# A change to a kernel

A Trainium2 kernel in raw Bass. Each change is traced through the code before it is run; then its result is given, and at the end why.

## The inputs

From the reference program:

~~~python
kernel_name = 'mk_conv_attn_hybrid_d2_conv_nchw128_r4_58730a'
~~~

The reference program's inputs, by name, type and shape:

~~~text
x: float32 [8, 32, 16, 16]
L0_conv_w_dw: float32 [16, 1, 5, 5]
L0_conv_ln_w: float32 [16]
L0_conv_w_off: float32 [3, 16]
L0_conv_wq: float32 [32, 32]
L0_conv_wk: float32 [32, 32]
L0_conv_wv: float32 [32, 32]
L0_conv_wo: float32 [32, 32]
L0_conv_rpe: float32 [4, 31, 31]
L1_ffn_gate_w: float32 [16, 32]
L1_ffn_gate_b: float32 [16]
L1_ffn_weight1: float32 [16, 33, 128]
L1_ffn_weight2: float32 [16, 129, 32]
~~~

## The kernel

This version passes the check below. Parts that the changes do not touch are left out, as marked.

~~~python
from contextlib import ExitStack
import numpy as np
import concourse.bass as bass
from concourse import mybir
F32 = mybir.dt.float32
BF16 = mybir.dt.bfloat16
U32 = mybir.dt.uint32
ALU = mybir.AluOpType
ACT = mybir.ActivationFunctionType
AX = mybir.AxisListType
P = 128
B, C = 8, 32
IMG = 16
M = IMG * IMG
NHALF = M // P
G = 2
GC = C // G
HG = 2
DH = C // (G * HG)
KS, STRIDE, PAD = 5, 4, 2
PADIMG = IMG + 2 * PAD
NK = IMG // STRIDE
N = NK * NK
RPE = 2 * IMG - 1
RPAD = RPE + 1
MAXSHIFT = 4
WIN = IMG + 1 + MAXSHIFT
NE, HID = 16, 128
E4 = P // C
EQ = NE // E4
TOPK = 8
NT = 2
B4 = B // NT
EPS = 1e-5
BUSY = {
    "xn_ready": 45, "off_ready": 22, "off_blk_ready": 28, "w_smp_ready": 20, "xs_ready": 8,
    "d_prob_ready": 12, "prob_copied": 3, "t1_ready": 20, "t1_copied": 7, "t2_ready": 12,
    "picked_ready": 16, "pooled_ready": 9, "hidden_ready": 3, "out2_ready": 15,
}
QK_SCALE = float(DH) ** -0.5
OFFSET = 1.0 / NK * 0.5 * (IMG - 1)
SCORE_BOUND = float(C)
TAKEN = -3e38
SHUT = 2.0 ** 40
def columns(*widths):
    places, at = {}, 0
    for name, width in widths:
        places[name] = (at, at + width)
        at += width
    return places, at
CONST_COLS, NCONST = columns(
    ("same_b", B), ("eps", 1), ("bound", 1), ("head", HG), ("ref_x", 1), ("at_row", 4), ("at_pixel", 3),
    ("points", 2 * N),
    ("ident", P), ("center", P), ("avg", P),
    ("same_b4", NT * B), ("minus_b4", B4), ("row_b", B), ("row_slot", E4), ("frac_x", IMG), ("steps", MAXSHIFT),
    ("shut", P), ("center_c", P))
CONST_CUTS = (0, CONST_COLS["ident"][0], CONST_COLS["same_b4"][0], CONST_COLS["shut"][0], NCONST)
WEIGHT_COLS, NWEIGHT = columns(
    ("wq", G * C), ("dw", KS * KS), ("ln_w", 1), ("w_off", 3), ("wkvo", 3 * G * C), ("rpe", G * HG * RPAD),
    ("gate_w", NE), ("gate_b", 1), ("bias1", NE), ("bias2", C))
WEIGHT_CUT = WEIGHT_COLS["wkvo"][0]
def table_columns():
    half = 0.5 * (IMG - 1)
    at = half * ((0.5 / IMG * 2 - 1) - ((np.arange(NK) + 0.5) / NK * 2 - 1)) + IMG - 1
    least = np.floor(at - OFFSET).astype(int)
    assert (np.floor(at + OFFSET) - least).max() <= MAXSHIFT
    return least.tolist(), at - least
def shape_constants():
    c = np.zeros((P, NCONST), np.float32)
    def put(name, a):
        lo, hi = CONST_COLS[name]
        c[:, lo:hi] = np.broadcast_to(np.asarray(a, np.float64).reshape(len(a), -1), (P, hi - lo))
    p = np.arange(P)
    avg = (p[:, None] // GC == p[None, :] // GC) / GC
    put("avg", avg)
# ... lines 76 to 84 left out
    ref_y, ref_x = np.repeat(ref, NK), np.tile(ref, NK)
# ... lines 86 to 99 left out
def build(nc, x_in, consts_in, weights_in, w1_in, w2_in, out):
    with ExitStack() as ctx:
        def sb(name, shape, dt=F32):
            return ctx.enter_context(nc.sbuf_tensor(name, shape, dt))
        def sem(name):
            return ctx.enter_context(nc.semaphore(name))
        ps = ctx.enter_context(nc.psum_tensor("ps", [P, 8 * 512], F32))
        def bank(n, cols=512):
            return ps[:, 512 * n:512 * n + cols]
# ... lines 109 to 113 left out
        def const(name):
            lo, hi = CONST_COLS[name]
            return cst[:, lo:hi]
        def weight(name):
            lo, hi = WEIGHT_COLS[name]
            return wts[:, lo:hi]
# ... lines 120 to 142 left out
        off_blk = sb("off_blk", [P, G, B, N])
        warm = sb("warm", [P, 8])
        zeros = sb("zeros", [P, P], BF16)
        th = sb("th", [P, 2, G * B * N])
        half_tanh = sb("half_tanh", [P, G * B * N])
# ... lines 148 to 152 left out
        w_smp = sb("w_smp", [P, NHALF, G * B * N])
        xs = sb("xs", [P, G, B * N])
        kv = sb("kv", [P, 2, G, NT, HG, B4 * N])
        vo = sb("vo", [P, G, NT, B4 * C])
        back_to_n = sb("back_to_n", [P, P])
        txh = sb("txh", [P, G])
        tx = sb("tx", [P, G])
        over = sb("over", [P, G, MAXSHIFT])
        odd_over = sb("odd_over", [P, G])
        odd = sb("odd", [P, G])
        pairs = sb("pairs", [P, G, MAXSHIFT // 2])
        whole = sb("whole", [P, G])
        frac = sb("frac", [P, G])
        dist = sb("dist", [P, G, IMG])
        tap_next = sb("tap_next", [P, G, IMG])
        tap_prev = sb("tap_prev", [P, G, IMG])
        tap_both = sb("tap_both", [P, G, IMG])
        tap_here = sb("tap_here", [P, G, IMG])
        win = sb("win", [P, IMG * HG, IMG + 1])
        here = sb("here", [P, G, HG, IMG, IMG])
        left = sb("left", [P, G, HG, IMG, IMG])
        right = sb("right", [P, G, HG, IMG, IMG])
        d_max = sb("d_max", [P, NHALF, 32])
        d_sub = sb("d_sub", [P, NHALF, 32, N])
        d_exp = sb("d_exp", [P, NHALF, 32, N])
        d_sum = sb("d_sum", [P, NHALF, 32])
        d_rec = sb("d_rec", [P, NHALF, 32])
        d_prob = sb("d_prob", [P, NHALF, 32, N])
        prob_t = sb("prob_t", [P, NHALF, G, NT, P])
        x_nat = sb("x_nat", [P, NT, M])
        wo_sum = sb("wo_sum", [P, G])
        wo_c = sb("wo_c", [P, G, C])
        woblk_c = sb("woblk_c", [P, G, B, C])
        vo_c = sb("vo_c", [P, G, NT, B4 * C])
        x2 = sb("x2", [P, NHALF, B, C])
        ln_c = sb("ln_c", [P, 2, NHALF, B, C])
        ln_sq = sb("ln_sq", [P, NHALF, B, C + 1])
        ln_ss = sb("ln_ss", [P, 2, NHALF, B])
        ln_std = sb("ln_std", [P, 2, NHALF, B])
        ln_rstd = sb("ln_rstd", [P, 2, NHALF, B])
        c_scaled = sb("c_scaled", [P, NHALF, B, C])
        u_sq = sb("u_sq", [P, NHALF, B, C + 1])
        t1 = sb("t1", [P, NHALF, B, C])
        t1_t = sb("t1_t", [P, NT, M])
        e_tok = sb("e_tok", [P, B, NHALF, M])
        e_sum = sb("e_sum", [P, B, NHALF])
        e_rec = sb("e_rec", [P, B, NHALF])
        ot = sb("ot", [P, NT, M])
        o_n = sb("o_n", [P, NHALF, B, C])
        t2 = sb("t2", [P, NHALF, B, C])
        t2_t = sb("t2_t", [P, NT, M])
        logits = sb("logits", [P, M])
        g_low = sb("g_low", [P, 1])
        g_exp = sb("g_exp", [P, M])
        g_sum = sb("g_sum", [P, 1])
        g_rec = sb("g_rec", [P, 1])
        chosen = sb("chosen", [P, M])
        top = sb("top", [P, TOPK])
        rest = sb("rest", [P, M])
        picked = sb("picked", [P, M])
        picked_t = sb("picked_t", [P, NHALF, P])
        pooled = sb("pooled", [P, EQ, E4, B])
        hidden = sb("hidden", [P, NE, B])
        own = sb("own", [P, E4, C])
        out2 = sb("out2", [P, C])
        out2_blk = sb("out2_blk", [P, B, C])
        y_sb = sb("y_sb", [P, NT, M])
        xnt_ps = bank(0).rearrange("p (h g c) -> p h g c", h=NHALF, g=G)
        off_ps = [bank(n, G * B * N) for n in (0, 1, 4)]
        row_ps = [ps[:, 1024 * g:1024 * g + 1024].rearrange("p (r c) -> p r c", c=RPAD) for g in range(G)]
        pt_ps = ps[:, 0:1024].rearrange("p (h g t m) -> p h g t m", h=NHALF, g=G, t=NT)
        t1t_ps = [bank(t, M) for t in range(NT)]
        ot_ps = [bank(t, M) for t in range(NT)]
        y_ps = [bank(t, M) for t in range(NT)]
        qpad_ps = [bank(2 + g, PADIMG * PADIMG).rearrange("p (y x) -> p y x", y=PADIMG) for g in range(G)]
        q_ps = [qpad_ps[g][:, PAD:PAD + IMG, PAD:PAD + IMG] for g in range(G)]
        att_ps = [bank(2 + h, B * C) for h in range(NHALF)]
# ... lines 230 to 244 left out
        s_banks = [(2, 3), (6, 7), (2, 3), (4, 5)]
        first_banks = [(2, 3), (4, 5)]
        def banks(pair, cols):
            return ps[:, 512 * pair[0]:512 * pair[0] + 1024].rearrange("p (b q) -> p b q", b=2)[:, :, 0:cols]
        x_loaded = [sem(f"x_loaded{g}") for g in range(G)]
        const_loaded = [sem(f"const_loaded{n}") for n in range(4)]
        weights_loaded = [sem(f"weights_loaded{n}") for n in range(2)]
        w1_loaded, w2_loaded = sem("w1_loaded"), sem("w2_loaded")
        stored = sem("stored")
        dve_step, pool_step, act_step = sem("dve_step"), sem("pool_step"), sem("act_step")
        gn_var_ready, gn_std_ready, xn_ready = sem("gn_var_ready"), sem("gn_std_ready"), sem("xn_ready")
        wq_ready, wkvo_ready, gate_blk_ready = sem("wq_ready"), sem("wkvo_ready"), sem("gate_blk_ready")
        back_to_n_ready = sem("back_to_n_ready")
        rpe_blk_ready, qpad_zeroed = sem("rpe_blk_ready"), sem("qpad_zeroed")
        pooled_zeroed, zeros_set = sem("pooled_zeroed"), sem("zeros_set")
        q_done, q_copied = sem("q_done"), sem("q_copied")
        xn_turned, xn_tok_copied, x_nat_loaded = sem("xn_turned"), sem("xn_tok_copied"), sem("x_nat_loaded")
        wo_c_ready, eps_set = sem("wo_c_ready"), sem("eps_set")
        off_ready = sem("off_ready")
        centered, squared, var_done = sem("centered"), sem("squared"), sem("var_done")
        off_std_ready, off_n_ready = sem("off_std_ready"), sem("off_n_ready")
        off_blk_ready, off_done = sem("off_blk_ready"), sem("off_done")
        tanh_ready, txh_ready, half_tanh_ready = sem("tanh_ready"), sem("txh_ready"), sem("half_tanh_ready")
        points_ready, a_rel_ready = sem("points_ready"), sem("a_rel_ready")
        a_smp_ready = sem("a_smp_ready")
        w_smp_ready = sem("w_smp_ready")
        hat_rel_ready, masks_ready, taps_ready = sem("hat_rel_ready"), sem("masks_ready"), sem("taps_ready")
        sampled, xs_ready = sem("sampled"), sem("xs_ready")
        k_done, v_done, k_ready, v_ready = sem("k_done"), sem("v_done"), sem("k_ready"), sem("v_ready")
        vo_done, vo_copied = sem("vo_done"), sem("vo_copied")
        rows_done, win_copied = sem("rows_done"), sem("win_copied")
        shifts_done, left_edge_zeroed = sem("shifts_done"), sem("left_edge_zeroed")
        hat_smp_ready = sem("hat_smp_ready")
        part_ready = [sem(f"part_ready{g}") for g in range(G)]
        logits_done, d_sub_ready = sem("logits_done"), sem("d_sub_ready")
        d_exp_ready, d_rec_ready = sem("d_exp_ready"), sem("d_rec_ready")
        d_prob_ready = [sem(f"d_prob_ready{h}") for h in range(NHALF)]
        prob_turned, prob_copied, att_done = sem("prob_turned"), sem("prob_copied"), sem("att_done")
        ln_c_ready, ln_sq_ready, ln_ss_ready, ln_std_ready = (
            sem("ln_c_ready"), sem("ln_sq_ready"), sem("ln_ss_ready"), sem("ln_std_ready"))
        t1_ready, t1_turned = sem("t1_ready"), sem("t1_turned")
        t1_copied = [sem(f"t1_copied{t}") for t in range(NT)]
        scores_done, exp_ready, e_sum_ready = sem("scores_done"), sem("exp_ready"), sem("e_sum_ready")
        c_scaled_ready, e_rec_ready = sem("c_scaled_ready"), sem("e_rec_ready")
        ot_done, ot_copied, o_turned, x2_ready = sem("ot_done"), sem("ot_copied"), sem("o_turned"), sem("x2_ready")
        t2_ready, t2_turned, g_done = sem("t2_ready"), sem("t2_turned"), sem("g_done")
        t2_copied = [sem(f"t2_copied{t}") for t in range(NT)]
        logits_copied, g_low_ready, g_exp_ready = sem("logits_copied"), sem("g_low_ready"), sem("g_exp_ready")
        picked_ready, picked_turned, picked_copied = sem("picked_ready"), sem("picked_turned"), sem("picked_copied")
        pooled_done, pooled_ready, hidden_done = sem("pooled_done"), sem("pooled_ready"), sem("hidden_done")
        hidden_ready = sem("hidden_ready")
        out2_done, out2_ready = sem("out2_done"), sem("out2_ready")
        y_done, y_ready = sem("y_done"), sem("y_ready")
        def conv_view(g, i):
            rows = qpad_ps[g][:, STRIDE * i:STRIDE * i + KS, :]
            return bass.AP(tensor=rows.tensor, offset=rows.offset,
                           ap=[list(rows.ap[0]), [STRIDE, NK], [PADIMG, KS], [1, KS]])
        block = ctx.enter_context(nc.Block())
        def tap(engine, product, g, window, shift, weights, x0=0):
            return engine.tensor_tensor(
                product[:, g, :, :, x0:], window[:, :, x0 + shift:IMG + shift].rearrange("p (y h) x -> p h y x", h=HG),
                weights[:, g, x0:].unsqueeze(1).unsqueeze(1).to_broadcast([P, HG, IMG, IMG - x0]), ALU.mult)
        def by_denominator(engine, h):
            return engine.tensor_tensor(d_prob[:, h], d_exp[:, h], d_rec[:, h].unsqueeze(2).to_broadcast([P, 32, N]),
                                        ALU.mult)
        def scale_by_sum(engine, t):
            batches = slice(B4 * t, B4 * t + B4)
            return engine.tensor_tensor(
                c_scaled[:, :, batches], ln_c[:, 0, :, batches],
                e_sum[:, batches].rearrange("p b h -> p h b").unsqueeze(3).to_broadcast([P, NHALF, B4, C]), ALU.mult)
        @block.sync
        def _(sp):
            def load_const(n):
                cols = slice(CONST_CUTS[n], CONST_CUTS[n + 1])
                sp.dma_start(cst[:, cols], consts_in[:, cols]).then_inc(const_loaded[n], 16)
            sp.dma_start(x_sb[:, 0, :], x_in[0]).then_inc(x_loaded[0], 16)
            load_const(0)
            load_const(1)
# ... lines 323 to 334 left out
        def _(pool):
            steps = [0]
            def link(ins):
                steps[0] += 1
                ins.then_inc(pool_step, 1)
                pool.wait_ge(pool_step, steps[0])
# ... lines 341 to 343 left out
            def blocks(dst, src, n_groups, width):
                return nc.gpsimd.tensor_tensor(
                    dst, src.unsqueeze(2).to_broadcast([P, n_groups, B, width]),
                    same_b.unsqueeze(1).unsqueeze(3).to_broadcast([P, n_groups, B, width]), ALU.mult)
# ... lines 348 to 379 left out
            link(nc.gpsimd.tensor_tensor(whole[:, :], pairs[:, :, 0], pairs[:, :, 1], ALU.add))
            link(nc.gpsimd.tensor_tensor(frac[:, :], tx[:, :], whole[:, :], ALU.subtract))
            link(nc.gpsimd.tensor_tensor(dist[:, :, :], frac[:, :].unsqueeze(2).to_broadcast([P, G, IMG]),
                                         const("frac_x").unsqueeze(1).to_broadcast([P, G, IMG]), ALU.subtract))
            nc.gpsimd.tensor_scalar(tap_next[:, :, :], dist[:, :, :], 0.0, None, ALU.max)
            link(nc.gpsimd.tensor_scalar(tap_prev[:, :, :], dist[:, :, :], -1.0, 0.0, ALU.mult, ALU.max))
            pool.wait_ge(hat_smp_ready, 1)
            for h in range(NHALF):
                nc.gpsimd.tensor_tensor(w_smp[:, h], hat_smp[:, h], hat_smp[:, 2], ALU.mult).then_inc(w_smp_ready, 1)
            link(nc.gpsimd.tensor_tensor(tap_both[:, :, :], tap_next[:, :, :], tap_prev[:, :, :], ALU.add))
            nc.gpsimd.tensor_scalar(tap_here[:, :, :], tap_both[:, :, :], -1.0, 1.0, ALU.mult,
                                    ALU.add).then_inc(taps_ready, 1)
            pool.wait_ge(win_copied, 1)
            pool.wait_ge(taps_ready, 1)
            tap(nc.gpsimd, left, 0, win, -1, tap_prev, 1).then_inc(part_ready[0], 1)
            tap(nc.gpsimd, right, 0, win, 1, tap_next).then_inc(part_ready[0], 1)
            tap(nc.gpsimd, here, 0, win, 0, tap_here).then_inc(part_ready[0], 1)
            pool.wait_ge(wo_c_ready, 1)
            for g in range(G):
                blocks(woblk_c[:, g].unsqueeze(1), wo_c[:, g].unsqueeze(1), 1, C).then_inc(wkvo_ready, 1)
            pool.wait_ge(d_rec_ready, 1)
            by_denominator(nc.gpsimd, 0).then_inc(d_prob_ready[0], 1)
            pool.wait_ge(ln_c_ready, NHALF)
            pool.wait_ge(e_sum_ready, NHALF + 1)
            scale_by_sum(nc.gpsimd, 0).then_inc(c_scaled_ready, 1)
            pool.wait_ge(e_rec_ready, 1)
            for h in range(NHALF):
                last = nc.gpsimd.tensor_tensor(
                    o_n[:, h], ln_c[:, 1, h],
                    e_rec[:, :, h].unsqueeze(2).to_broadcast([P, B, C]), ALU.mult)
            link(last)
            for h in range(NHALF):
                nc.gpsimd.tensor_tensor(x2[:, h], o_n[:, h], ln_c[:, 0, h], ALU.subtract).then_inc(x2_ready, 1)
        @block.scalar
        def _(act):
            act.dma_start(x_sb[:, 1, :], x_in[1]).then_inc(x_loaded[1], 16)
            act.dma_start(wts[:, 0:WEIGHT_CUT], weights_in[:, 0:WEIGHT_CUT]).then_inc(weights_loaded[0], 16)
            warmed = [0]
            def load_table(func):
                n = warmed[0]
                warmed[0] += 1
                nc.scalar.activation(warm[:, n:n + 1], zeros[:, 0:1], func)
            act.wait_ge(zeros_set, 1)
            load_table(ACT.Sqrt)
            act.dma_start(w2_sb[:, :, :], w2_in[:, 0:HID, :].rearrange("e h o -> h e o")).then_inc(w2_loaded, 16)
            act.wait_ge(const_loaded[0], 16)
            act.wait_ge(gn_var_ready, 1)
            nc.scalar.activation(gn_std[:, :], meanvar[:, :, 1], ACT.Sqrt, bias=const("eps")).then_inc(gn_std_ready, 1)
            def copy_q(g):
                act.wait_ge(off_ready, g + 1)
                nc.scalar.activation(q_sb[:, g].rearrange("p (y x) -> p y x", y=IMG), q_ps[g],
                                     ACT.Copy).then_inc(q_copied, 1)
            act.wait_ge(xn_turned, 1)
            nc.scalar.activation(xn_tok[:, :, :, :], xnt_ps, ACT.Copy, scale=0.5).then_inc(xn_tok_copied, 1)
            copy_q(0)
            act.wait_ge(centered, 1)
            nc.scalar.activation(off_sq[:, :], cen_ps, ACT.Square).then_inc(squared, 1)
            act.wait_ge(var_done, 1)
            nc.scalar.activation(off_std[:, :], var_ps, ACT.Sqrt, bias=const("eps")).then_inc(off_std_ready, 1)
            load_table(ACT.Gelu)
            act.wait_ge(off_n_ready, 1)
            nc.scalar.activation(off_blk[:, :, :, :], off_nblk[:, :, :, :], ACT.Gelu).then_inc(off_blk_ready, 1)
            copy_q(1)
            for j in range(2):
                act.wait_ge(off_done, j + 1)
                nc.scalar.activation(th[:, j], off_ps[j], ACT.Tanh).then_inc(tanh_ready, 1)
            act.wait_ge(off_done, 3)
            nc.scalar.activation(txh[:, :], tx_ps, ACT.Tanh).then_inc(txh_ready, 1)
            def distance(a, k, axis, place):
                act.wait_ge(points_ready, axis + 1)
                return nc.scalar.activation(a[:, k], points[:, axis], ACT.Abs, bias=const(place)[:, k:k + 1],
                                            scale=-1.0)
            for k in range(4):
                distance(a_rel, k, 0, "at_row").then_inc(a_rel_ready, 1)
            for k in range(3):
                distance(a_smp, k, 0 if k < NHALF else 1, "at_pixel").then_inc(a_smp_ready, 1)
            act.wait_ge(a_smp_ready, 3)
            nc.scalar.activation(hat_smp[:, :, :], a_smp[:, :, :], ACT.Relu, bias=1.0, scale=-1.0).then_inc(
                hat_smp_ready, 1)
            act.wait_ge(off_done, 4)
            nc.scalar.activation(half_tanh[:, :], off_ps[2], ACT.Tanh, scale=0.5).then_inc(half_tanh_ready, 1)
            load_table(ACT.Exp)
            act.wait_ge(shifts_done, 1)
            nc.scalar.activation(win[:, :, :], row_ps[0][:, :, 0:IMG + 1], ACT.Copy).then_inc(win_copied, 1)
            def copy_heads(w, ready):
                for hh in range(HG):
                    nc.scalar.activation(kv[:, w, :, :, hh], kv_ps[w].rearrange("p g (t j) -> p g t j", t=NT), ACT.Copy,
                                         scale=const("head")[:, hh:hh + 1]).then_inc(ready, 1)
            act.wait_ge(k_done, 1)
            copy_heads(0, k_ready)
            act.wait_ge(d_sub_ready, 1)
            nc.scalar.activation(d_exp[:, 0], d_sub[:, 0], ACT.Exp).then_inc(d_exp_ready, 1)
            act.wait_ge(v_done, 1)
            copy_heads(1, v_ready)
            act.wait_ge(d_sub_ready, 2)
            nc.scalar.activation(d_exp[:, 1], d_sub[:, 1], ACT.Exp).then_inc(d_exp_ready, 1)
            load_table(ACT.Sqrt)
            act.wait_ge(vo_done, 1)
            nc.scalar.activation(vo_c[:, :, :, :], voc_ps, ACT.Copy).then_inc(vo_copied, 1)
            for h in range(NHALF):
                act.wait_ge(prob_turned, h + 1)
                nc.scalar.activation(prob_t[:, h], pt_ps[:, h], ACT.Copy).then_inc(prob_copied, 1)
            act.wait_ge(vo_done, 2)
            nc.scalar.activation(vo[:, :, :, :], vo_ps, ACT.Copy).then_inc(vo_copied, 1)
            for h in range(NHALF):
                act.wait_ge(att_done, h + 1)
                centred = att_ps[h].rearrange("p (b c) -> p b c", b=B)
                nc.scalar.activation(ln_sq[:, h, :, 0:C], centred, ACT.Square,
                                     scale=float(C) ** -0.5).then_inc(ln_sq_ready, 1)
                nc.scalar.activation(ln_c[:, 0, h], centred, ACT.Copy).then_inc(ln_c_ready, 1)
            for h in range(NHALF):
                act.wait_ge(ln_ss_ready, h + 1)
                nc.scalar.activation(ln_std[:, 0, h], ln_ss[:, 0, h], ACT.Sqrt).then_inc(ln_std_ready, 1)
            load_table(ACT.Exp)
            act.wait_ge(t1_turned, 1)
            nc.scalar.activation(t1_t[:, 0], t1t_ps[0], ACT.Copy).then_inc(t1_copied[0], 1)
            def exponent(dst, scores):
                return nc.scalar.activation(dst, scores, ACT.Exp, bias=const("bound"))
            for h in range(NHALF):
                act.wait_ge(scores_done, h + 1)
                exponent(e_tok[:, 0:2, h], banks(first_banks[h], M)).then_inc(exp_ready, 1)
            for n in range(1, B // 2):
                act.wait_ge(scores_done, NHALF + n)
                exponent(e_tok[:, 2 * n:2 * n + 2].rearrange("p b h q -> p b (h q)"),
                         banks(s_banks[n], 512)).then_inc(exp_ready, 1)
            for t in range(NT):
                act.wait_ge(ot_done, t + 1)
                nc.scalar.activation(ot[:, t], ot_ps[t], ACT.Copy).then_inc(ot_copied, 1)
            load_table(ACT.Sqrt)
            for h in range(NHALF):
                act.wait_ge(ln_c_ready, NHALF + h + 1)
                nc.scalar.activation(u_sq[:, h, :, 0:C], ln_c[:, 1, h], ACT.Square,
                                     scale=float(C) ** -0.5).then_inc(ln_sq_ready, 1)
            for h in range(NHALF):
                act.wait_ge(ln_ss_ready, NHALF + h + 1)
                nc.scalar.activation(ln_std[:, 1, h], ln_ss[:, 1, h], ACT.Sqrt).then_inc(ln_std_ready, 1)
            load_table(ACT.Exp)
            act.wait_ge(t2_turned, 1)
            nc.scalar.activation(t2_t[:, 0], t2t_ps[0], ACT.Copy).then_inc(t2_copied[0], 1)
            act.wait_ge(g_done, 1)
            nc.scalar.activation(logits[:, :], g_ps, ACT.Copy).then_inc(logits_copied, 1)
            act.wait_ge(g_low_ready, 1)
            nc.scalar.activation(g_exp[:, :], logits[:, :], ACT.Exp, bias=g_low[:, 0:1],
                                 accum_out=g_sum[:, 0:1]).then_inc(g_exp_ready, 1)
            load_table(ACT.Gelu)
            act.wait_ge(hidden_done, 1)
            nc.scalar.activation(hidden[:, :, :], hid_ps.rearrange("p q e b -> p (q e) b"),
                                 ACT.Gelu).then_inc(hidden_ready, 1)
            act.wait_ge(y_done, 2)
            nc.scalar.activation(y_sb[:, 1, :], y_ps[1], ACT.Copy).then_inc(act_step, 1)
            act.wait_ge(act_step, 1)
            act.dma_start(out[1], y_sb[:, 1, :]).then_inc(stored, 16)
        @block.tensor
        def _(pe):
            mm = nc.tensor.matmul
            def nx_rows(nx):
                return slice(nx * P // NK, (nx + 1) * P // NK)
            def keep_busy(wait, n_bank):
                for _ in range(BUSY[wait]):
                    mm(bank(n_bank, P), zeros[:, :], zeros[:, :], start=True, stop=True)
            pe.wait_ge(zeros_set, 1)
            keep_busy("xn_ready", 7)
            pe.wait_ge(wq_ready, 2)
            pe.wait_ge(qpad_zeroed, 1)
            for g in range(G):
                for gi in range(G):
                    pe.wait_ge(xn_ready, gi + 1)
                    last = mm(q_ps[g], wblk[:, 0, gi, g].rearrange("p b o -> p (b o)"),
                              xn[:, gi].rearrange("p (y x) -> p y x", y=IMG), start=(gi == 0), stop=(gi == G - 1))
                last.then_inc(q_done, 1)
            pe.wait_ge(const_loaded[1], 16)
            for h in range(NHALF):
                for g in range(G):
                    last = nc.tensor.transpose(xnt_ps[:, h, g], xn[:, g, h * P:(h + 1) * P], ident)
            last.then_inc(xn_turned, 1)
# ... lines 555 to 566 left out
            def offset(j, start=True):
                return mm(off_ps[j], weight("w_off")[:, j:j + 1].to_broadcast([P, P]), cols, start=start, stop=True)
# ... lines 569 to 598 left out
            def project(w):
                for g in range(G):
                    for gi in range(G):
                        last = mm(kv_ps[w][:, g], wblk[:, 1 + w, gi, g].rearrange("p b o -> p (b o)"), xs[:, gi],
                                  start=(gi == 0), stop=(gi == G - 1))
                return last
            def turn_on(part, g, h, start=False):
                for hh in range(HG):
                    last = mm(lg_ps[:, h, g, :, hh], part[:, g, hh, 8 * h:8 * h + 8].rearrange("p y x -> p (y x)"),
                              back_to_n[:, :].rearrange("p (t j) -> p t j", t=NT), start=(start and hh == 0),
                              stop=True, is_transpose=True, skip_group_check=True)
                return last
# ... lines 611 to 642 left out
            for outputs, blk in ((voc_ps, woblk_c), (vo_ps, woblk)):
# ... lines 644 to 648 left out
                last.then_inc(vo_done, 1)
            keep_busy("d_prob_ready", 0)
            for h in range(NHALF):
                pe.wait_ge(d_prob_ready[h], 1)
                for g in range(G):
                    for t in range(NT):
# ... lines 655 to 657 left out
                last.then_inc(prob_turned, 1)
            keep_busy("prob_copied", 7)
            pe.wait_ge(vo_copied, 1)
            for h in range(NHALF):
                pe.wait_ge(prob_copied, h + 1)
                for t in range(NT):
                    for g in range(G):
# ... lines 665 to 667 left out
            t1_rows = t1[:, :, :, :].rearrange("p h b c -> p h (b c)")
            keep_busy("t1_ready", 6)
            pe.wait_ge(t1_ready, NHALF)
            for t in range(NT):
                for h in range(NHALF):
                    last = nc.tensor.transpose(t1t_ps[t][:, h * P:(h + 1) * P], t1_rows[:, h, P * t:P * t + P], ident)
                last.then_inc(t1_turned, 1)
            def score_pair(n, h):
                for k in range(2):
                    last = mm(bank(s_banks[n][k])[:, M * h:M * h + M],
                              t1_t[C * ((2 * n + k) % B4):C * ((2 * n + k) % B4) + C, n // 2, h * P:(h + 1) * P],
                              t1_t[C * ((2 * n + k) % B4):C * ((2 * n + k) % B4) + C, n // 2, :],
                              start=(h == 0), stop=True, skip_group_check=True)
                return last
            def score_first(h):
                for k in range(2):
                    last = mm(bank(first_banks[h][k], M), t1_t[C * k:C * k + C, 0, h * P:(h + 1) * P],
                              t1_t[C * k:C * k + C, 0, :], start=True, stop=True, skip_group_check=True)
                return last
            def attend(b, h):
                rows = slice(C * (b % B4), C * (b % B4) + C)
                return mm(ot_ps[b // B4][rows], t1[:, h, b], e_tok[:, b, h], start=(h == 0), stop=(h == NHALF - 1))
            def turn_back(t):
                pe.wait_ge(ot_copied, t + 1)
                for h in range(NHALF):
                    last = nc.tensor.transpose(bank(4 + h)[:, t * P:(t + 1) * P], ot[:, t, h * P:(h + 1) * P], ident)
                last.then_inc(o_turned, 1)
            keep_busy("t1_copied", 6)
            pe.wait_ge(ln_c_ready, NHALF)
            pe.wait_ge(vo_copied, 2)
            pe.wait_ge(t1_copied[0], 1)
            score_first(0).then_inc(scores_done, 1)
            pe.wait_ge(t1_copied[1], 1)
            score_pair(1, 0)
            score_first(1).then_inc(scores_done, 1)
# ... lines 703 to 721 left out
            for t in range(NT):
                for g in range(G):
                    mm(y_ps[t].rearrange("p (h m) -> p h m", h=NHALF), vo[:, g, t], prob_t[:, :, g, t],
                       start=(g == 0), stop=False, skip_group_check=True)
            keep_busy("t2_ready", 6)
            t2_rows = t2[:, :, :, :].rearrange("p h b c -> p h (b c)")
            for h in range(NHALF):
                pe.wait_ge(t2_ready, h + 1)
                for t in range(NT):
                    turned = nc.tensor.transpose(t2t_ps[t][:, h * P:(h + 1) * P], t2_rows[:, h, P * t:P * t + P], ident)
# ... lines 732 to 780 left out
            for t in range(NT):
                pe.wait_ge(out2_ready, t + 1)
                mm(y_ps[t], out2_blk[:, B4 * t:B4 * t + B4].rearrange("p b o -> p (b o)"), picked[:, :],
                   start=False, stop=True, skip_group_check=True).then_inc(y_done, 1)
        @block.vector
        def _(dve):
            steps = [0]
            def link(ins):
                steps[0] += 1
                ins.then_inc(dve_step, 1)
                dve.wait_ge(dve_step, steps[0])
            tt = nc.vector.tensor_tensor
            ts = nc.vector.tensor_scalar
            stt = nc.vector.scalar_tensor_tensor
            reduce = nc.vector.tensor_reduce
            nc.vector.memset(zeros[:, :], 0.0).then_inc(zeros_set, 1)
            nc.vector.memset(ps[:, 1024:2048], 0.0).then_inc(qpad_zeroed, 1)
            for g in range(G):
                dve.wait_ge(x_loaded[g], 16)
                link(nc.vector.bn_stats(stats[:, g], x_sb[:, g]))
                last = nc.vector.bn_aggr(meanvar[:, g], stats[:, g])
            last.then_inc(gn_var_ready, 1)
            dve.wait_ge(weights_loaded[0], 16)
# ... lines 804 to 807 left out
            dve.wait_ge(gn_std_ready, 1)
            link(nc.vector.reciprocal(gn_rstd[:, :], gn_std[:, :]))
            for g in range(G):
                ts(xn[:, g], x_sb[:, g], meanvar[:, g, 0:1], gn_rstd[:, g:g + 1], ALU.subtract,
# ... lines 812 to 824 left out
            dve.wait_ge(off_std_ready, 1)
            link(nc.vector.reciprocal(off_rstd[:, :, :].rearrange("p g n -> p (g n)"), off_std[:, :]))
            tt(off_nblk[:, :, :, :], off_wblk[:, :, :, :], off_rstd[:, :, :].unsqueeze(2).to_broadcast([P, G, B, N]),
               ALU.mult).then_inc(off_n_ready, 1)
# ... lines 829 to 841 left out
            def shifted(g, width, mask, by):
                return nc.vector.copy_predicated(
                    row_ps[g][:, :, 0:width], mask.bitcast(U32).unsqueeze(2).to_broadcast([P, IMG * HG, width]),
                    row_ps[g][:, :, by:by + width])
            dve.wait_ge(masks_ready, 1)
            dve.wait_ge(rows_done, 1)
            link(shifted(0, IMG + 3, over[:, 0, 1:2], 2))
            link(shifted(0, IMG + 2, over[:, 0, 3:4], 1))
            shifted(0, IMG + 1, odd[:, 0:1], 1).then_inc(shifts_done, 1)
            dve.wait_ge(rows_done, 2)
            link(shifted(1, IMG + 3, over[:, 1, 1:2], 2))
            link(shifted(1, IMG + 2, over[:, 1, 3:4], 1))
            dve.wait_ge(sampled, 1)
            dve.wait_ge(half_tanh_ready, 1)
            stt(out=xs[:, :, :].rearrange("p g n -> p (g n)"), in0=half_tanh[:, :], scalar=1.0,
                in1=xs_ps.rearrange("p g n -> p (g n)"), op0=ALU.add, op1=ALU.mult).then_inc(xs_ready, 1)
            shifted(1, IMG + 1, odd[:, 1:2], 1).then_inc(shifts_done, 1)
            dve.wait_ge(shifts_done, 2)
            dve.wait_ge(taps_ready, 1)
            dve.wait_ge(left_edge_zeroed, 1)
            tap(nc.vector, left, 1, row_ps[1], -1, tap_prev, 1).then_inc(part_ready[1], 1)
            tap(nc.vector, right, 1, row_ps[1], 1, tap_next).then_inc(part_ready[1], 1)
            tap(nc.vector, here, 1, row_ps[1], 0, tap_here).then_inc(part_ready[1], 1)
            lg_rows = [lg_ps[:, h].rearrange("p g t k (b n) -> p (g t k b) n", n=N) for h in range(NHALF)]
            for h in range(NHALF):
                dve.wait_ge(logits_done, h + 1)
                link(reduce(d_max[:, h], lg_rows[h], AX.X, ALU.max))
                tt(d_sub[:, h], lg_rows[h], d_max[:, h].unsqueeze(2).to_broadcast([P, 32, N]),
                   ALU.subtract).then_inc(d_sub_ready, 1)
            for h in range(NHALF):
                dve.wait_ge(d_exp_ready, h + 1)
                link(reduce(d_sum[:, h], d_exp[:, h], AX.X, ALU.add))
                if h == 0:
                    nc.vector.reciprocal(d_rec[:, h], d_sum[:, h]).then_inc(d_rec_ready, 1)
                else:
                    link(nc.vector.reciprocal(d_rec[:, h], d_sum[:, h]))
                    by_denominator(nc.vector, h).then_inc(d_prob_ready[h], 1)
            def by_token(a):
                return a.unsqueeze(2).to_broadcast([P, B, C])
            dve.wait_ge(eps_set, 1)
            for h in range(NHALF):
                dve.wait_ge(ln_sq_ready, h + 1)
                reduce(ln_ss[:, 0, h], ln_sq[:, h], AX.X, ALU.add).then_inc(ln_ss_ready, 1)
            for h in range(NHALF):
                dve.wait_ge(ln_std_ready, h + 1)
                dve.wait_ge(ln_c_ready, h + 1)
                link(nc.vector.reciprocal(ln_rstd[:, 0, h], ln_std[:, 0, h]))
                tt(t1[:, h], ln_c[:, 0, h], by_token(ln_rstd[:, 0, h]), ALU.mult).then_inc(t1_ready, 1)
            dve.wait_ge(t1_turned, 2)
            nc.vector.tensor_copy(t1_t[:, 1], t1t_ps[1]).then_inc(t1_copied[1], 1)
            for h in range(NHALF):
                dve.wait_ge(exp_ready, h + 1)
                reduce(e_sum[:, 0:2, h], e_tok[:, 0:2, h], AX.X, ALU.add).then_inc(e_sum_ready, 1)
            for n in range(1, B // 2):
                dve.wait_ge(exp_ready, NHALF + n)
                reduce(e_sum[:, 2 * n:2 * n + 2], e_tok[:, 2 * n:2 * n + 2], AX.X, ALU.add).then_inc(e_sum_ready, 1)
            dve.wait_ge(e_sum_ready, NHALF + 3)
            sums = e_sum[:, :, :].rearrange("p b h -> p h b")
            scale_by_sum(nc.vector, 1).then_inc(c_scaled_ready, 1)
            for h in range(NHALF):
                stt(out=u_sq[:, h, :, C], in0=sums[:, h], scalar=EPS, in1=sums[:, h], op0=ALU.mult, op1=ALU.mult)
            dve.wait_ge(o_turned, NT)
            dve.wait_ge(c_scaled_ready, NT)
            for h in range(NHALF):
                tt(ln_c[:, 1, h], o_ps[h], c_scaled[:, h], ALU.add).then_inc(ln_c_ready, 1)
            for h in range(NHALF):
                dve.wait_ge(ln_sq_ready, NHALF + h + 1)
                reduce(ln_ss[:, 1, h], u_sq[:, h], AX.X, ALU.add).then_inc(ln_ss_ready, 1)
            for h in range(NHALF):
                dve.wait_ge(ln_std_ready, NHALF + h + 1)
                link(nc.vector.reciprocal(ln_rstd[:, 1, h], ln_std[:, 1, h]))
                tt(t2[:, h], ln_c[:, 1, h], by_token(ln_rstd[:, 1, h]), ALU.mult).then_inc(t2_ready, 1)
            nc.vector.reciprocal(e_rec[:, :, :], e_sum[:, :, :]).then_inc(e_rec_ready, 1)
            dve.wait_ge(t2_turned, NT)
            nc.vector.tensor_copy(t2_t[:, 1], t2t_ps[1]).then_inc(t2_copied[1], 1)
            dve.wait_ge(logits_copied, 1)
            link(nc.vector.max(top[:, :], logits[:, :]))
            ts(g_low[:, :], top[:, 0:1], -1.0, None, ALU.mult).then_inc(g_low_ready, 1)
            link(nc.vector.match_replace(rest[:, :], top[:, :], logits[:, :], TAKEN))
            dve.wait_ge(g_exp_ready, 1)
            stt(out=chosen[:, :], in0=rest[:, :], scalar=0.5 * TAKEN, in1=g_exp[:, :], op0=ALU.is_le, op1=ALU.mult)
            link(nc.vector.reciprocal(g_rec[:, :], g_sum[:, :]))
            ts(picked[:, :], chosen[:, :], g_rec[:, 0:1], None, ALU.mult).then_inc(picked_ready, 1)
            dve.wait_ge(picked_turned, 1)
            nc.vector.tensor_copy(picked_t[:, :, :], pickt_ps).then_inc(picked_copied, 1)
            dve.wait_ge(pooled_zeroed, 1)
            dve.wait_ge(pooled_done, 1)
            for e in range(E4):
                nc.vector.tensor_copy(
                    pooled[C * e:C * e + C, :, e, :],
                    pool_ps.rearrange("p (b q e) -> p e q b", q=EQ, e=E4)[:, e]).then_inc(pooled_ready, 1)
            dve.wait_ge(out2_done, 1)
            link(tt(own[:, :, :], out2_ps, const("row_slot").unsqueeze(2).to_broadcast([P, E4, C]), ALU.mult))
            link(reduce(out2[:, :], own[:, :, :].rearrange("p e o -> p o e"), AX.X, ALU.add))
            for t in range(NT):
                batches = slice(B4 * t, B4 * t + B4)
                tt(out2_blk[:, batches], out2[:, :].unsqueeze(1).to_broadcast([P, B4, C]),
                   const("row_b")[:, batches].unsqueeze(2).to_broadcast([P, B4, C]), ALU.mult).then_inc(out2_ready, 1)
            dve.wait_ge(y_done, 1)
            nc.vector.tensor_copy(y_sb[:, 0, :], y_ps[0]).then_inc(y_ready, 1)
def kernel(x, L0_conv_w_dw, L0_conv_ln_w, L0_conv_w_off, L0_conv_wq, L0_conv_wk, L0_conv_wv, L0_conv_wo, L0_conv_rpe,
           L1_ffn_gate_w, L1_ffn_gate_b, L1_ffn_weight1, L1_ffn_weight2):
    import concourse.bacc as bacc
    from concourse.bass_utils import run_bass_kernel_spmd
    x_rows = np.ascontiguousarray(np.asarray(x).reshape(B, G, GC, M).transpose(1, 0, 2, 3).reshape(G, P, M))
    w = np.zeros((P, NWEIGHT), np.float32)
    def put(name, a):
        lo, hi = WEIGHT_COLS[name]
        a = np.asarray(a).reshape(len(a), -1)
        w[:, lo:hi] = np.tile(a, (P // len(a), 1))
# ... lines 952 to 956 left out
    put("wkvo", wkvo.reshape(3, C, G, GC).transpose(3, 0, 2, 1))
    table = np.zeros((RPAD, G * HG, RPAD), np.float32)
    table[:RPE, :, :RPE] = np.asarray(L0_conv_rpe).transpose(1, 0, 2)
    put("rpe", table)
# ... lines 961 to 973 left out
    args = [nc.dram_tensor(name, a.shape, mybir.dt.from_np(a.dtype), kind="ExternalInput").ap()
            for name, a in arrays.items()]
    y = nc.dram_tensor("y", (NT, P, M), F32, kind="ExternalOutput").ap()
# ... lines 977 to 980 left out
~~~

## The check

Each version is built for the chip and then run in the instruction-level simulator with its race detector on. The run must end, and the outputs must be finite and agree with the reference within bounds. A version can fail by a data race, a semaphore race, a deadlock, NaN or inf, wrong values, a read of memory that it has not written, or a refusal by the build. The simulator fills memory that was never written with NaN and refuses most reads of bytes that still belong to an earlier tile. The race detector takes semaphore waits and drains, with what follows from them, as order. Queue order serves between TensorE's matmuls and transposes, except in the row-tile case below; on another engine it does not order a compute instruction's write after an earlier compute instruction's read, whatever the distance. It also counts as data races, when nothing orders them, two engines on one PSUM bank and 32-partition quadrant, reads included; two matmuls from different row tiles of one tiling mode into one bank and quadrant; and two Pool instructions in which different Q7 cores both read or both write the same 16 partitions, the cores being counted from each operand's start partition. A wait on an engine's compute instruction covers its earlier compute instructions. Most reads of SBUF or PSUM bytes last written under another tensor's name are refused, padding included.

## Change 1, to the kernel above

~~~diff
--- before.py
+++ after.py
@@ -34,7 +34,7 @@
 EPS = 1e-5
 BUSY = {
     "xn_ready": 45, "off_ready": 22, "off_blk_ready": 28, "w_smp_ready": 20, "xs_ready": 8,
-    "d_prob_ready": 12, "prob_copied": 3, "t1_ready": 20, "t1_copied": 7, "t2_ready": 12,
+    "d_prob_ready": 0, "prob_copied": 3, "t1_ready": 20, "t1_copied": 7, "t2_ready": 12,
     "picked_ready": 16, "pooled_ready": 9, "hidden_ready": 3, "out2_ready": 15,
 }
 QK_SCALE = float(DH) ** -0.5
@@ -188,7 +188,7 @@
         ln_c = sb("ln_c", [P, 2, NHALF, B, C])
         ln_sq = sb("ln_sq", [P, NHALF, B, C + 1])
         ln_ss = sb("ln_ss", [P, 2, NHALF, B])
-        ln_std = sb("ln_std", [P, 2, NHALF, B])
+        ln_log = sb("ln_log", [P, 2, NHALF, B])
         ln_rstd = sb("ln_rstd", [P, 2, NHALF, B])
         c_scaled = sb("c_scaled", [P, NHALF, B, C])
         u_sq = sb("u_sq", [P, NHALF, B, C + 1])
@@ -280,8 +280,8 @@
         d_exp_ready, d_rec_ready = sem("d_exp_ready"), sem("d_rec_ready")
         d_prob_ready = [sem(f"d_prob_ready{h}") for h in range(NHALF)]
         prob_turned, prob_copied, att_done = sem("prob_turned"), sem("prob_copied"), sem("att_done")
-        ln_c_ready, ln_sq_ready, ln_ss_ready, ln_std_ready = (
-            sem("ln_c_ready"), sem("ln_sq_ready"), sem("ln_ss_ready"), sem("ln_std_ready"))
+        ln_c_ready, ln_sq_ready, ln_ss_ready, ln_log_ready, ln_rstd_ready = (
+            sem("ln_c_ready"), sem("ln_sq_ready"), sem("ln_ss_ready"), sem("ln_log_ready"), sem("ln_rstd_ready"))
         t1_ready, t1_turned = sem("t1_ready"), sem("t1_turned")
         t1_copied = [sem(f"t1_copied{t}") for t in range(NT)]
         scores_done, exp_ready, e_sum_ready = sem("scores_done"), sem("exp_ready"), sem("e_sum_ready")
@@ -415,10 +415,10 @@
             act.dma_start(x_sb[:, 1, :], x_in[1]).then_inc(x_loaded[1], 16)
             act.dma_start(wts[:, 0:WEIGHT_CUT], weights_in[:, 0:WEIGHT_CUT]).then_inc(weights_loaded[0], 16)
             warmed = [0]
-            def load_table(func):
+            def load_table(func, bias=0.0):
                 n = warmed[0]
                 warmed[0] += 1
-                nc.scalar.activation(warm[:, n:n + 1], zeros[:, 0:1], func)
+                nc.scalar.activation(warm[:, n:n + 1], zeros[:, 0:1], func, bias=bias)
             act.wait_ge(zeros_set, 1)
             load_table(ACT.Sqrt)
             act.dma_start(w2_sb[:, :, :], w2_in[:, 0:HID, :].rearrange("e h o -> h e o")).then_inc(w2_loaded, 16)
@@ -458,7 +458,7 @@
                 hat_smp_ready, 1)
             act.wait_ge(off_done, 4)
             nc.scalar.activation(half_tanh[:, :], off_ps[2], ACT.Tanh, scale=0.5).then_inc(half_tanh_ready, 1)
-            load_table(ACT.Exp)
+            load_table(ACT.Ln, 1.0)
             act.wait_ge(shifts_done, 1)
             nc.scalar.activation(win[:, :, :], row_ps[0][:, :, 0:IMG + 1], ACT.Copy).then_inc(win_copied, 1)
             def copy_heads(w, ready):
@@ -473,7 +473,6 @@
             copy_heads(1, v_ready)
             act.wait_ge(d_sub_ready, 2)
             nc.scalar.activation(d_exp[:, 1], d_sub[:, 1], ACT.Exp).then_inc(d_exp_ready, 1)
-            load_table(ACT.Sqrt)
             act.wait_ge(vo_done, 1)
             nc.scalar.activation(vo_c[:, :, :, :], voc_ps, ACT.Copy).then_inc(vo_copied, 1)
             for h in range(NHALF):
@@ -487,10 +486,13 @@
                 nc.scalar.activation(ln_sq[:, h, :, 0:C], centred, ACT.Square,
                                      scale=float(C) ** -0.5).then_inc(ln_sq_ready, 1)
                 nc.scalar.activation(ln_c[:, 0, h], centred, ACT.Copy).then_inc(ln_c_ready, 1)
-            for h in range(NHALF):
-                act.wait_ge(ln_ss_ready, h + 1)
-                nc.scalar.activation(ln_std[:, 0, h], ln_ss[:, 0, h], ACT.Sqrt).then_inc(ln_std_ready, 1)
-            load_table(ACT.Exp)
+            def inverse_root(k, h):
+                act.wait_ge(ln_ss_ready, NHALF * k + h + 1)
+                nc.scalar.activation(ln_log[:, k, h], ln_ss[:, k, h], ACT.Ln).then_inc(ln_log_ready, 1)
+                act.wait_ge(ln_log_ready, NHALF * k + h + 1)
+                nc.scalar.activation(ln_rstd[:, k, h], ln_log[:, k, h], ACT.Exp, scale=-0.5).then_inc(ln_rstd_ready, 1)
+            for h in range(NHALF):
+                inverse_root(0, h)
             act.wait_ge(t1_turned, 1)
             nc.scalar.activation(t1_t[:, 0], t1t_ps[0], ACT.Copy).then_inc(t1_copied[0], 1)
             def exponent(dst, scores):
@@ -505,15 +507,12 @@
             for t in range(NT):
                 act.wait_ge(ot_done, t + 1)
                 nc.scalar.activation(ot[:, t], ot_ps[t], ACT.Copy).then_inc(ot_copied, 1)
-            load_table(ACT.Sqrt)
             for h in range(NHALF):
                 act.wait_ge(ln_c_ready, NHALF + h + 1)
                 nc.scalar.activation(u_sq[:, h, :, 0:C], ln_c[:, 1, h], ACT.Square,
                                      scale=float(C) ** -0.5).then_inc(ln_sq_ready, 1)
             for h in range(NHALF):
-                act.wait_ge(ln_ss_ready, NHALF + h + 1)
-                nc.scalar.activation(ln_std[:, 1, h], ln_ss[:, 1, h], ACT.Sqrt).then_inc(ln_std_ready, 1)
-            load_table(ACT.Exp)
+                inverse_root(1, h)
             act.wait_ge(t2_turned, 1)
             nc.scalar.activation(t2_t[:, 0], t2t_ps[0], ACT.Copy).then_inc(t2_copied[0], 1)
             act.wait_ge(g_done, 1)
@@ -883,9 +882,8 @@
                 dve.wait_ge(ln_sq_ready, h + 1)
                 reduce(ln_ss[:, 0, h], ln_sq[:, h], AX.X, ALU.add).then_inc(ln_ss_ready, 1)
             for h in range(NHALF):
-                dve.wait_ge(ln_std_ready, h + 1)
+                dve.wait_ge(ln_rstd_ready, h + 1)
                 dve.wait_ge(ln_c_ready, h + 1)
-                link(nc.vector.reciprocal(ln_rstd[:, 0, h], ln_std[:, 0, h]))
                 tt(t1[:, h], ln_c[:, 0, h], by_token(ln_rstd[:, 0, h]), ALU.mult).then_inc(t1_ready, 1)
             dve.wait_ge(t1_turned, 2)
             nc.vector.tensor_copy(t1_t[:, 1], t1t_ps[1]).then_inc(t1_copied[1], 1)
@@ -908,8 +906,7 @@
                 dve.wait_ge(ln_sq_ready, NHALF + h + 1)
                 reduce(ln_ss[:, 1, h], u_sq[:, h], AX.X, ALU.add).then_inc(ln_ss_ready, 1)
             for h in range(NHALF):
-                dve.wait_ge(ln_std_ready, NHALF + h + 1)
-                link(nc.vector.reciprocal(ln_rstd[:, 1, h], ln_std[:, 1, h]))
+                dve.wait_ge(ln_rstd_ready, NHALF + h + 1)
                 tt(t2[:, h], ln_c[:, 1, h], by_token(ln_rstd[:, 1, h]), ALU.mult).then_inc(t2_ready, 1)
             nc.vector.reciprocal(e_rec[:, :, :], e_sum[:, :, :]).then_inc(e_rec_ready, 1)
             dve.wait_ge(t2_turned, NT)
~~~

### Trace

1. The hunks, in order.
 - `BUSY["d_prob_ready"]` goes from 12 to 0, so 12 matmuls into PSUM bank 0 disappear.
 - `ln_std` becomes `ln_log`, same shape `[P, 2, NHALF, B]`.
 - Semaphore `ln_std_ready` goes; `ln_log_ready` and `ln_rstd_ready` come.
 - `load_table` gains `bias=0.0`.
 - The warm-up before `win` becomes `ACT.Ln` with bias 1.0.
 - `load_table(ACT.Sqrt)` before `vo_c` goes.
 - The first Sqrt loop and its Exp warm-up give way to `inverse_root(0, h)`.
 - The second Sqrt warm-up, Sqrt loop and Exp warm-up give way to `inverse_root(1, h)`.
 - DVE: two linked reciprocals go, and the waits move to `ln_rstd_ready`.

2. The busy count. `keep_busy` runs `for _ in range(BUSY[wait])`; with 0 its body never runs. It holds no wait and no increment, so no order goes with it. The 12 matmuls had `start=True` on columns 0:128 of bank 0, which clears that bank's written bits. Does a later write need that clearing? `pt_ps` covers 1024 columns as h, g, t, m = 2·2·2·128, so h=0 is bank 0 and h=1 is bank 1. The turning lines (655 to 657) are left out. The printed loop treats h=0 and h=1 alike, and bank 1 never had these filler matmuls. That supports independence but does not show the flags. The outputs are named as turned probabilities; the Trainium skill's PSUM page says a 1- or 2-byte transpose never accumulates, but these are fp32, so that sentence does not settle it. The printed lines show no dependence on the filler, and a small uncertainty stays.

3. Storage. `ln_log` takes the bytes of `ln_std`. Who writes it before it is read? `activation(ln_log[:, k, h], ln_ss[:, k, h], ACT.Ln)` writes `[P, 8]`, and the next activation reads exactly `ln_log[:, k, h]`. `ln_rstd[:, k, h]` is now written by ACT alone, and DVE reads it through `by_token`. All four (k, h) blocks are written. No printed use of `ln_std` or `ln_std_ready` survives the diff.

4. Warm-up columns. `warm` is `[P, 8]`. The calls are now Sqrt, Gelu, Ln, Gelu, so n = 0, 1, 2, 3. Can the Ln call give -inf? Its input is `zeros[:, 0:1]` = 0 and the bias is 1.0, so it evaluates ln(1) = 0. A scalar bias of 1.0 is already a legal operand form in the `hat_smp` Relu. The explicit 0.0 handed to Sqrt and Gelu adds zero. The bf16 input comes after `act.wait_ge(zeros_set, 1)`. Nothing infinite is produced.

5. Semaphore values in `inverse_root`.
 - k=0, h=0: wait `ln_ss_ready` 1, Ln raises `ln_log_ready` to 1, wait 1, Exp raises `ln_rstd_ready` to 1.
 - k=0, h=1: the values are 2, 2, 2, 2.
 - k=1, h=0: `NHALF * 1 + 0 + 1` = 3 throughout.
 - k=1, h=1: 4 throughout.
 Each new semaphore is incremented by ACT only, four times. The same-engine read after write of `ln_log` has its completion wait, `act.wait_ge(ln_log_ready, NHALF * k + h + 1)`. No other increment can meet that wait early.

6. DVE, first norm. It waits `ln_rstd_ready` h+1 and `ln_c_ready` h+1, then multiplies `ln_c[:, 0, h]` by `ln_rstd[:, 0, h]`. Both operands are from ACT instructions whose increments are awaited. Could `ln_c_ready` be at 2 through DVE's own increments? Those sit later in the DVE program, after these waits, so the two counted are ACT's.

7. DVE, second norm. `ln_c[:, 1, h]` is a DVE result, and the removed `link` used to give a completion wait on all earlier DVE work. Does the read in `t2` still have order? DVE's add raises `ln_c_ready` to NHALF+h+1; ACT waits for it before squaring into `u_sq` and raising `ln_sq_ready`; DVE waits `ln_sq_ready` NHALF+h+1 before the reduce. For h=1 that is 4, ahead of both t2 multiplies. The chain covers the read without the link.

8. The same question for `u_sq[:, h, :, C]`, written by the two `stt` calls without an increment. They precede the `ln_c` adds on DVE, so the wait on `ln_c_ready` covers them, and ACT's `ln_sq_ready` carries this back to DVE before the reduce. `e_rec` reads `e_sum` after `dve.wait_ge(e_sum_ready, NHALF + 3)` = 5, the total of 2+3 reduces. Neither leaned on the removed links.

9. Other consumers of the links. `link` counts its own calls, so `dve_step` waits shrink together with the increments. No printed line of another engine waits on `dve_step`. PE waits `t1_ready` 2 before turning t1, and `t2_ready` h+1 for t2; both are increments of the multiplies and cover earlier DVE instructions. Pool waits `e_rec_ready` 1, which comes after the t2 multiplies, before reading `ln_c[:, 1, h]`.

10. Deadlock. ACT raises `ln_sq_ready` to 2 and `ln_c_ready` to 2 before `inverse_root(0, 0)`. DVE performs both reduces, raising `ln_ss_ready` to 2, before waiting `ln_rstd_ready` 1. ACT then needs `t1_turned`, for which PE needs `t1_ready` 2, for which DVE needs `ln_rstd_ready` 2, already issued ahead on ACT. In the second norm both reduces again precede the first `ln_rstd_ready` 3 wait. There is no cycle.

11. PSUM. The new Ln and Exp work in SBUF on both sides, so no bank gains an accessor. `att_ps` in banks 2 and 3 is still last read by the `ln_c` copies, and PE waits `ln_c_ready` NHALF before `score_first(0)` writes bank 2.

12. Arithmetic. exp(-0.5·ln v) = v^(-1/2), equal to the reciprocal of the root. `scale=-0.5` is on the Exp, with bias zero. Is v positive? In the first norm it is a mean square plus the column awaited by `eps_set`; its fill is in left-out lines. In the second, column C is EPS·sum². The self score is near 32 and the bound constant `SCORE_BOUND` is C = 32, so a sum is of order 1 or above and v is at least about 1e-5. ln v is then at least about -11.5, and an fp32 rounding of it shifts the result by about 1e-6 or less relative. Top-8 picking could magnify this only for a near tie.

13. Tables. The Trainium skill's ScalarE page names a set holding both exp and ln, and says the back end loads a table before any activation that needs one; removed warm-ups therefore cost time at most. Copy, Square, Exp and Ln keep their meaning.

14. Forecast. The riskiest new access is DVE's read of `ln_rstd`, now written by ACT, closed by `dve.wait_ge(ln_rstd_ready, NHALF + h + 1)` and its first-norm twin. What remains is a near tie in the top-8 and the unseen flags in bank 0. Neither is shown to fail, so a pass is expected.

Verdict before the run: it passes the check (chance of passing: 90 in 100).

### Result

The version passed the check. It also gave the right result on a Trainium2 chip.

## Why change 1 passed

A near version produced NaN or inf:

~~~text
NonfiniteError: dt.bfloat16@zeros_set:[[128, 128], [1, 1]]_acted has 128 nonfinite elements, 100%
~~~

From that version to this one:

~~~diff
--- before.py
+++ after.py
@@ -416,8 +416,8 @@
             act.dma_start(wts[:, 0:WEIGHT_CUT], weights_in[:, 0:WEIGHT_CUT]).then_inc(weights_loaded[0], 16)
             warmed = [0]
-            def load_table(func):
+            def load_table(func, bias=0.0):
                 n = warmed[0]
                 warmed[0] += 1
-                nc.scalar.activation(warm[:, n:n + 1], zeros[:, 0:1], func)
+                nc.scalar.activation(warm[:, n:n + 1], zeros[:, 0:1], func, bias=bias)
             act.wait_ge(zeros_set, 1)
             load_table(ACT.Sqrt)
@@ -459,5 +459,5 @@
             act.wait_ge(off_done, 4)
             nc.scalar.activation(half_tanh[:, :], off_ps[2], ACT.Tanh, scale=0.5).then_inc(half_tanh_ready, 1)
-            load_table(ACT.Ln)
+            load_table(ACT.Ln, 1.0)
             act.wait_ge(shifts_done, 1)
             nc.scalar.activation(win[:, :, :], row_ps[0][:, :, 0:IMG + 1], ACT.Copy).then_inc(win_copied, 1)
~~~

The easiest place to break was the new table warm-up. It feeds `zeros[:, 0:1]` to `ACT.Ln`, and the logarithm of 0 is not finite. `load_table(ACT.Ln, 1.0)` passes a bias of 1.0. By the ScalarE skill page an ACTIVATE computes func(scale * in + bias), so this is ln(1) = 0.

The near version had `load_table(ACT.Ln)`, with no bias. Its message names a bfloat16 operand, `zeros_set`, and counts 128 nonfinite elements, 100%. That fits the one-column, 128-partition result of the warm-up; the match to this call rests on the two differing hunks. The rule that a nonfinite result of an activation stops the run, even in `warm`, which no printed line reads, comes from the message.

The real data path holds too. `act.wait_ge(ln_log_ready, NHALF * k + h + 1)` makes ACT wait for the Ln before the Exp reads `ln_log`. `dve.wait_ge(ln_rstd_ready, NHALF + h + 1)` and its first-norm twin hold DVE until `ln_rstd` is written. In the second norm, `ln_ss` comes from squares plus EPS times the squared sum, so the logarithm's input is positive while the sum is nonzero.

The trace in hindsight. The forecast was right. Step 4 decided it: it asked "Can the Ln call give -inf?" and closed that with ln(1) = 0, exactly what the near version lacked. Steps 5 to 8 close the ordering risks that came with the removed links. The result settles two open doubts for the tested inputs: the bank 0 flags of step 2, after the 12 filler matmuls went, and the near tie in the top-8 of step 12. Step 2 rested on left-out lines for the turning of the probabilities, and step 12 on a left-out fill of the first norm's extra column and on an estimated score near 32.

To carry over. When a change swaps the function of a dummy activation that warms a table, evaluate the new function on the dummy input with its scale and bias: the simulator rejects a nonfinite result of an activation even where no printed line reads it.
